# A change to a kernel

A Trainium2 kernel in raw Bass. Each change is traced through the code before it is run; then its result is given, and at the end why.

## The inputs

From the reference program:

~~~python
kernel_name = 'mk_recurrent_d1_jaxref_r4_e9a0b2'
~~~

The reference program's inputs, by name, type and shape:

~~~text
L0_attn_x: float32 [4, 1024, 256]
L0_attn_W_in: float32 [8, 1024, 256]
L0_attn_conv_w: float32 [8, 512, 4]
L0_attn_conv_b: float32 [8, 512]
L0_attn_W_x: float32 [8, 48, 512]
L0_attn_W_dt: float32 [8, 512, 16]
L0_attn_b_dt: float32 [8, 512]
L0_attn_A_log: float32 [8, 512, 16]
L0_attn_D_par: float32 [8, 512]
L0_attn_W_out: float32 [8, 256, 512]
L0_ffn_Wr: float32 [256, 8]
L0_ffn_W1: float32 [8, 256, 1024]
L0_ffn_b1: float32 [8, 1024]
L0_ffn_W2: float32 [8, 1024, 256]
L0_ffn_b2: float32 [8, 256]
~~~

## The kernel

This version passes the check below. Parts that the changes do not touch are left out, as marked.

~~~python
from contextlib import ExitStack
import numpy as np
# ... lines 3 to 8 stand in the diff
P = 128
LAYERS, BATCH, SEQ, D = 8, 4, 1024, 256
INNER, STATES, TAPS, RANK = 512, 16, 4, 16
TOK = BATCH * SEQ
T = 512
TC = T // P
CB = INNER // P
DB = D // P
HALVES = SEQ // T
ITERS = LAYERS * BATCH
UPL = BATCH * HALVES
# ... lines 20 to 25 stand in the diff
ON_GPSIMD = [2, 5, 7, 10, 13]
ON_VECTOR = [n for n in range(STATES) if n not in ON_GPSIMD]
NV, NG = len(ON_VECTOR), len(ON_GPSIMD)
COL_A = 0
COL_W = COL_A + CB * STATES
COL_CB = COL_W + CB * TAPS
COL_DT = COL_CB + CB
# ... lines 33 to 36 left out
FRONT_BANKS = 3
assert FRONT % FRONT_BANKS == 0
FRONT_ACT, FRONT_VEC = FRONT - CB, CB
BACK = CB + DB
SCAN_0 = CB
DBU_0 = 2 * CB
HT_0 = 2 * TC
BACK_0 = BACK * UPL
def act_reads(U, item):
# ... lines 46 to 113 stand in the diff
        sem = lambda name: ctx.enter_context(nc.semaphore(name))
        w_in_sb = sb("w_in_sb", [P, DB, 2 * INNER])
        w_x_sb = sb("w_x_sb", [P, CB, RANK + 2 * STATES])
        w_dt_sb = sb("w_dt_sb", [RANK, INNER])
        w_out_sb = sb("w_out_sb", [P, CB, D])
        params = sb("params", [P, LAYERS, NPAR])
        cur = [sb(f"cur{h}", [P, NPAR]) for h in range(2)]
        u = [sb(f"u{h}", [P, CB, T]) for h in range(2)]
        zs = [sb(f"zs{h}", [P, CB, T]) for h in range(2)]
# ... lines 123 to 126 left out
        alive = sb("alive", [P, T])
# ... lines 128 to 145 left out
        ps_b = ctx.enter_context(nc.psum_tensor("ps_b", [P, 2, T], F32))
        ps_s = ctx.enter_context(nc.psum_tensor("ps_s", [P, 2, INNER], F32))
        ps_f = ctx.enter_context(nc.psum_tensor("ps_f", [P, FRONT_BANKS, 512], F32))
        ps_k = ctx.enter_context(nc.psum_tensor("ps_k", [P, 512], F32))
        par_in, par_set = sem("par_in"), sem("par_set")
        w_in_in, w_x_in, w_out_in = sem("w_in_in"), sem("w_x_in"), sem("w_out_in")
        front_ready, front_act, front_vec = sem("front_ready"), sem("front_act"), sem("front_vec")
        halo_set, xpad_set, conv_step, conv_done = sem("halo_set"), sem("xpad_set"), sem("conv_step"), sem("conv_done")
        th_set, u_done = sem("th_set"), sem("u_done")
        exp_done, log_done, soft_step = sem("exp_done"), sem("log_done"), sem("soft_step")
        delta_done = sem("delta_done")
        over_part = sem("over_part")
        over_set, over_counted, over_read, dead_set = sem("over_set"), sem("over_counted"), sem("over_read"), sem("dead_set")
        alive_set, alive_out, xm_set = sem("alive_set"), sem("alive_out"), sem("xm_set")
        par_exp, pool_waited = sem("par_exp"), sem("pool_waited")
        cur_set, duB_done, duB_turned, decay_done = sem("cur_set"), sem("duB_done"), sem("duB_turned"), sem("decay_done")
        scanned, state_turned, carried = sem("scanned"), sem("state_turned"), sem("carried")
        yv_added, prod_done, yg_added, y_done = sem("yv_added"), sem("prod_done"), sem("yg_added"), sem("y_done")
        back_ready, back_read, gated_done = sem("back_ready"), sem("back_read"), sem("gated_done")
        block = ctx.enter_context(nc.Block())
# ... lines 166 to 172 left out
        def _(sp):
            sp.dma_start(params[:], par).then_inc(par_in, 16)
            def store_alive(U, h, it):
                sp.wait_ge(alive_set, U + 1)
                sp.dma_start(alive_dram[:, bass.ds((it % BATCH) * SEQ + h * T, T)], alive[0:1, :]).then_inc(alive_out, 16)
            def load_in(layer):
                sp.dma_start(w_in_sb[:], w_in[:, :, bass.ds(layer * 2 * INNER, 2 * INNER)]).then_inc(w_in_in, 16)
            def load_x(layer):
                sp.dma_start(w_x_sb[:], w_x[:, :, bass.ds(layer * (RANK + 2 * STATES), RANK + 2 * STATES)]).then_inc(w_x_in, 16)
                sp.dma_start(w_dt_sb[:], w_dt[:, bass.ds(layer * INNER, INNER)]).then_inc(w_x_in, 16)
            def load_out(layer):
                sp.dma_start(w_out_sb[:], w_out[:, :, bass.ds(layer * D, D)]).then_inc(w_out_in, 16)
            def stores(layer):
                for b in range(BATCH):
                    for h in range(HALVES):
                        store_alive((layer * BATCH + b) * HALVES + h, h, b)
            load_in(0)
            load_x(0)
            load_out(0)
            with sp.Fori(1, LAYERS) as layer:
                stores(layer - 1)
                sp.wait_ge(front_ready, (layer * UPL - 1) * FRONT + Z_IN + CB)
                load_in(layer)
                sp.wait_ge(front_ready, (layer * UPL - 1) * FRONT + DT_IN + CB)
                load_x(layer)
                sp.wait_ge(back_ready, layer * UPL * BACK)
                load_out(layer)
            stores(LAYERS - 1)
            sp.wait_ge(alive_out, 16 * LAYERS * UPL)
        @block.gpsimd
        def _(pool):
            def wait_counted(semaphore, count):
                pool.wait_ge(semaphore, count)
                pool.sem_inc(pool_waited, 1)
            def unit(U, h, it, more):
                for n in range(STATES + 2):
                    if n < STATES:
                        for t in range(TC):
                            if n == 0:
                                wait_counted(front_act, act_reads(U, DU_T + t))
                            if t == 0:
                                wait_counted(duB_turned, U * STATES * CB + CB * n + CB)
                            nc.gpsimd.tensor_scalar(duB[n % 2][:, t, :], duT[:, t, :],
                                                    bc[h][:, t * 2 * STATES + n:t * 2 * STATES + n + 1], 1.0,
                                                    ALU.mult, ALU.mult).then_inc(duB_done, 1)
                    if n - 2 in ON_GPSIMD[1:]:
                        g = ON_GPSIMD.index(n - 2)
                        for t in range(TC):
                            pool.wait_ge(prod_done, U * TC * NG + TC * g + t + 1)
                            if g > 1:
                                pool.wait_ge(yg_added, U * TC * (NG - 1) + TC * (g - 2) + t + 1)
                            nc.gpsimd.tensor_tensor(yg[:, t, :], yg[:, t, :], prod[:, t % 2, :], ALU.add).then_inc(yg_added, 1)
            units(pool, unit)
        @block.scalar
        def _(act):
# ... lines 228 to 244 left out
            def relu_abs(U, h, j):
                bias = cur[h][:, COL_DT + j:COL_DT + j + 1]
# ... lines 247 to 291 left out
            def unit(U, h, it, more):
                for n in range(STATES + 1):
                    if n < STATES:
                        for j in range(CB):
# ... lines 296 to 299 left out
                            nc.scalar.activation(decay[:, j, :], delta[h][:, j, :], ACT.Exp,
                                                 scale=cur[h][:, a:a + 1]).then_inc(decay_done, 1)
# ... lines 302 to 502 left out
        def _(pe):
            def bank(U, item):
                before = item - FRONT_BANKS
# ... lines 506 to 512 left out
            def count_over(U, h):
                pe.wait_ge(over_set, U + 1)
                pe.wait_ge(back_read, BACK_0 + BACK * U - (BACK if h == 1 else 2 * BACK))
                for k in range(DB):
                    last = nc.tensor.matmul(ps_k[:], ones_mat[:], xm[:, k, :], start=(k == 0), stop=(k == DB - 1))
                last.then_inc(over_counted, 1)
            def in_proj(U, h, it, item):
# ... lines 520 to 523 left out
                for k in range(DB):
                    last = nc.tensor.matmul(out, w_in_sb[:, k, item * P:(item + 1) * P],
                                            xm[:, k, :], start=(k == 0), stop=(k == DB - 1))
                last.then_inc(front_ready, 1)
            def dt_raw_proj(U, h, it):
# ... lines 529 to 531 left out
                for k in range(CB):
                    last = nc.tensor.matmul(out[0:RANK, :], w_x_sb[:, k, 0:RANK], u[h][:, k, :],
                                            start=(k == 0), stop=(k == CB - 1))
                last.then_inc(front_ready, 1)
            def bc_proj(U, h):
                out = bank(U, BC_IN)
                for t in range(TC):
                    for k in range(CB):
                        last = nc.tensor.matmul(out[:, t * 2 * STATES:(t + 1) * 2 * STATES],
# ... lines 541 to 547 left out
            def turn_du(U, t):
                pe.wait_ge(delta_done, U + 2)
                out = bank(U, DU_T + t)
                for j in range(CB):
                    last = nc.tensor.transpose(out[:, j * P:(j + 1) * P], du[:, j, t * P:(t + 1) * P], ident[:])
# ... lines 553 to 568 left out
            def turn_duB(U, n, j):
# ... lines 570 to 572 left out
                for t in range(TC):
                    last = nc.tensor.transpose(ps_b[:, j % 2, t * P:(t + 1) * P], duB[n % 2][:, t, j * P:(j + 1) * P], ident[:])
                last.then_inc(duB_turned, 1)
            def turn_state(U, n, t):
# ... lines 577 to 585 left out
                for j in range(CB):
                    last = nc.tensor.transpose(ps_s[:, t % 2, j * P:(j + 1) * P], state[n % 2][:, j, t * P:(t + 1) * P], ident[:])
                last.then_inc(state_turned, 1)
            def turn_y(U, j, counts):
                pe.wait_ge(y_done, TC * U + 2 * TC)
                if j == 0:
                    pe.wait_ge(over_read, counts)
                pe.wait_ge(back_read, BACK_0 + BACK * U + j)
                for t in range(TC):
                    last = nc.tensor.transpose(ps_k[:, t * P:(t + 1) * P], yv[:, t, j * P:(j + 1) * P], ident[:])
                last.then_inc(back_ready, 1)
            def out_proj(U, it, k):
# ... lines 598 to 600 left out
                for j in range(CB):
                    last = nc.tensor.matmul(ps_k[:], w_out_sb[:, j, k * P:(k + 1) * P], gated[:, j, :],
                                            start=(j == 0), stop=(j == CB - 1))
                last.then_inc(back_ready, 1)
            def unit(U, h, it, more):
# ... lines 606 to 629 left out
                if h == 1:
                    for j in range(CB):
                        turn_y(U, j, U + 2 if more else U + 1)
                    for k in range(DB):
                        out_proj(U, it, k)
            pe.sem_inc(duB_turned, DBU_0)
            pe.sem_inc(state_turned, HT_0)
            count_over(0, 0)
            for n in range(STATES + 1):
# ... lines 639 to 696 stand in the diff
                sp.dma_start(xt[s % 2][:], x_v[s]).then_inc(x_in[s % 2], 16)
                if s:
                    sp.wait_ge(final, s)
                    sp.dma_start(out_v[s - 1], gate[(s - 1) % 2][:]).then_inc(stored[(s - 1) % 2], 16)
            sp.wait_ge(final, STEPS)
            sp.dma_start(out_v[STEPS - 1], gate[(STEPS - 1) % 2][:]).then_inc(stored[(STEPS - 1) % 2], 16)
            for i in range(2):
# ... lines 704 to 747 stand in the diff
                    for k in range(DB):
                        c = (i % 2) * D + k * P
                        last = nc.tensor.transpose(ps_h[:, (s % 2) * 2 + i // 2, c:c + P],
                                                   clean[s % 2][:, k, i * P:(i + 1) * P], ident[:])
# ... lines 752 to 815 stand in the diff
                    dve.wait_ge(cleaned, s)
                nc.vector.tensor_tensor(valid[:], src, src, ALU.is_equal)
# ... lines 818 to 824 stand in the diff
                if s + 1 < STEPS:
                    clean_up(s + 1)
                dve.wait_ge(s_turned, s + 1)
                dve.wait_ge(gate_set, TC * (s + 1))
                flat = lambda a: a[:].rearrange("p i d -> p (i d)")
# ... lines 830 to 847 stand in the diff
    a = {name.removeprefix("L0_"): np.asarray(v) for name, v in inputs.items()}
    def blocks(w, n):
        w = w.reshape(w.shape[:-2] + (n, P, w.shape[-1]))
        w = w[None] if w.ndim == 3 else w
        return np.ascontiguousarray(w.transpose(2, 1, 0, 3).reshape(P, n, -1))
    by_channel = lambda v: v.reshape(LAYERS, CB, P, -1).transpose(2, 0, 1, 3).reshape(P, LAYERS, -1)
    arrays = {
        "x": a["attn_x"].reshape(TOK, D),
        "w_in": blocks(a["attn_W_in"].transpose(0, 2, 1), DB),
        "w_x": blocks(a["attn_W_x"].transpose(0, 2, 1), CB),
        "w_dt": a["attn_W_dt"].transpose(2, 0, 1).reshape(RANK, LAYERS * INNER),
        "w_out": blocks(a["attn_W_out"].transpose(0, 2, 1), CB),
        "par": np.concatenate([by_channel(a["attn_" + n]) for n in ("A_log", "conv_w", "conv_b", "b_dt", "D_par")], axis=2),
        "wr": blocks(a["ffn_Wr"], DB),
        "w1": blocks(a["ffn_W1"], DB),
        "b1": a["ffn_b1"].reshape(EXPERTS * FB, P).T,
        "w2": blocks(a["ffn_W2"], FB),
        "b2": a["ffn_b2"].reshape(1, EXPERTS * D),
    }
# ... lines 867 to 873 stand in the diff
    got = run_bass_kernel_spmd(nc, [arrays], core_ids=[0])
    return got.results[0]["out"].reshape(BATCH, SEQ, D)
~~~

## The check

Each version is built for the chip and then run in the instruction-level simulator with its race detector on. The run must end, and the outputs must be finite and agree with the reference within bounds. A version can fail by a data race, a semaphore race, a deadlock, NaN or inf, wrong values, a read of memory that it has not written, or a refusal by the build. The simulator fills memory that was never written with NaN and refuses most reads of bytes that still belong to an earlier tile. The race detector takes semaphore waits and drains, with what follows from them, as order. Queue order serves between TensorE's matmuls and transposes, except in the row-tile case below; on another engine it does not order a compute instruction's write after an earlier compute instruction's read, whatever the distance. It also counts as data races, when nothing orders them, two engines on one PSUM bank and 32-partition quadrant, reads included; two matmuls from different row tiles of one tiling mode into one bank and quadrant; and two Pool instructions in which different Q7 cores both read or both write the same 16 partitions, the cores being counted from each operand's start partition. A wait on an engine's compute instruction covers its earlier compute instructions. Most reads of SBUF or PSUM bytes last written under another tensor's name are refused, padding included.

## Change 1, to the kernel above

~~~diff
--- before.py
+++ after.py
@@ -3,6 +3,7 @@
 import concourse.bass as bass
 from concourse import mybir
 F32 = mybir.dt.float32
+I32 = mybir.dt.int32
 ALU = mybir.AluOpType
 ACT = mybir.ActivationFunctionType
 AX_X = mybir.AxisListType.X
@@ -20,6 +21,8 @@
 EXPERTS, FF = 8, 1024
 FB = FF // P
 NTILE = TOK // P
+BLOCKS = (TOK + EXPERTS * (P - 1)) // P
+CONSTS = 4 + EXPERTS + NTILE + BLOCKS
 EPS = 1e-5
 FLT_MAX = float(np.finfo(np.float32).max)
 LIMIT = 1e7
@@ -46,68 +49,321 @@
     return FRONT_ACT * (U + 1) + item + 1 - (CB if item >= Z_IN + CB else 0)
 def vec_reads(U, j):
     return FRONT_VEC * (U + 1) + j + 1
-def normalise(nc, x, xn_dram, xres, ident):
+def experts(nc, x, xs_dram, ys_dram, wr, w1, b1, w2, b2, xres, ident, slot, pmax):
     with ExitStack() as ctx:
-        sb = lambda name, shape: ctx.enter_context(nc.sbuf_tensor(name, shape, F32))
+        sb = lambda name, shape, dt=F32: ctx.enter_context(nc.sbuf_tensor(name, shape, dt))
         sem = lambda name: ctx.enter_context(nc.semaphore(name))
-        xt = sb("ln_x", [P, NTILE, D])
-        stats = sb("ln_stats", [P, NTILE, nc.vector.BN_STATS_DIM])
-        mv = sb("ln_mv", [P, NTILE, 2])
-        std = sb("ln_std", [P, NTILE])
-        rstd = sb("ln_rstd", [P, NTILE])
-        eps = sb("ln_eps", [P, 1])
-        ps = ctx.enter_context(nc.psum_tensor("ln_ps", [P, 4, 512], F32))
-        x_in, id_set, stats_done, mv_done = sem("x_in"), sem("id_set"), sem("stats_done"), sem("mv_done")
-        eps_set, std_done, rstd_done = sem("eps_set"), sem("std_done"), sem("rstd_done")
-        xn_done, turned, kept, xn_out = sem("xn_done"), sem("turned"), sem("kept"), sem("xn_out")
-        block = ctx.enter_context(nc.Block())
-        @block.sync
-        def _(sp):
-            sp.dma_start(xt[:], x.rearrange("(i p) d -> p i d", p=P)).then_inc(x_in, 16)
-            sp.wait_ge(kept, NTILE)
-            sp.dma_start(xn_dram, xres[:]).then_inc(xn_out, 16)
-            sp.wait_ge(xn_out, 16)
-        @block.gpsimd
-        def _(pool):
-            nc.gpsimd.memset(ident[:], 0.0).then_inc(id_set, 1)
-            pool.wait_ge(id_set, 1)
-            nc.gpsimd.affine_select(out=ident[:], in_=ident[:], compare_op=ALU.not_equal, fill=1.0,
-                                    base=0, pattern=[[-1, P]], channel_multiplier=1).then_inc(id_set, 1)
-        @block.vector
-        def _(dve):
-            nc.vector.memset(eps[:], EPS).then_inc(eps_set, 1)
-            dve.wait_ge(x_in, 16)
-            for i in range(NTILE):
-                nc.vector.bn_stats(stats[:, i, :], xt[:, i, :]).then_inc(stats_done, 1)
-            for i in range(NTILE):
-                dve.wait_ge(stats_done, i + 1)
-                nc.vector.bn_aggr(mv[:, i, :], stats[:, i, :]).then_inc(mv_done, 1)
-            dve.wait_ge(std_done, 1)
-            nc.vector.reciprocal(rstd[:], std[:]).then_inc(rstd_done, 1)
-            dve.wait_ge(rstd_done, 1)
-            for i in range(NTILE):
-                nc.vector.tensor_scalar(xt[:, i, :], xt[:, i, :], mv[:, i, 0:1], rstd[:, i:i + 1],
-                                        ALU.subtract, ALU.mult).then_inc(xn_done, 1)
-        @block.scalar
-        def _(act):
-            act.wait_ge(eps_set, 1)
-            act.wait_ge(mv_done, NTILE)
-            nc.scalar.activation(std[:], mv[:, :, 1], ACT.Sqrt, bias=eps[:, 0:1]).then_inc(std_done, 1)
-            for i in range(NTILE):
-                act.wait_ge(turned, i + 1)
-                nc.scalar.activation(xres[:, :, i * P:(i + 1) * P],
-                                     ps[:, i % 4, 0:D].rearrange("p (k t) -> p k t", k=DB),
-                                     ACT.Copy).then_inc(kept, 1)
-        @block.tensor
-        def _(pe):
-            pe.wait_ge(id_set, 2)
-            for i in range(NTILE):
-                pe.wait_ge(xn_done, i + 1)
-                if i >= 4:
-                    pe.wait_ge(kept, i - 3)
-                for k in range(DB):
-                    last = nc.tensor.transpose(ps[:, i % 4, k * P:(k + 1) * P], xt[:, i, k * P:(k + 1) * P], ident[:])
-                last.then_inc(turned, 1)
+        w1_sb = sb("w1_sb", [P, EXPERTS, DB, FF])
+        w2_sb = sb("w2_sb", [P, EXPERTS, FB, D])
+        b1_sb = sb("b1_sb", [P, EXPERTS * FB])
+        b2_sb = sb("b2_sb", [1, EXPERTS * D])
+        wr_sb = sb("wr_sb", [P, DB, EXPERTS])
+        block_of = sb("block_of", [P, BLOCKS], I32)
+        ones_row = sb("ones_row", [1, P])
+        x_in, id_set, early_in, late_in = sem("x_in"), sem("id_set"), sem("early_in"), sem("late_in")
+        small_in, moved, nothing_set, cleared = sem("small_in"), sem("moved"), sem("nothing_set"), sem("cleared")
+        xt = w2_sb[:, EXPERTS // 2:].rearrange("p e f d -> p (e f d)").rearrange("p (i d) -> p i d", d=D)
+        with ExitStack() as inner:
+            sb = lambda name, shape, dt=F32: inner.enter_context(nc.sbuf_tensor(name, shape, dt))
+            sem = lambda name: inner.enter_context(nc.semaphore(name))
+            stats = sb("ln_stats", [P, NTILE, nc.vector.BN_STATS_DIM])
+            mv = sb("ln_mv", [P, NTILE, 2])
+            std = sb("ln_std", [P, NTILE])
+            rstd = sb("ln_rstd", [P, NTILE])
+            eps = sb("ln_eps", [P, 1])
+            before = sb("before", [P, P])
+            nothing = sb("nothing", [P, D])
+            ones = sb("ones", [P, P])
+            step = sb("step", [P, EXPERTS, NTILE])
+            block_no = sb("block_no", [P, BLOCKS, EXPERTS])
+            order = sb("order", [P, NTILE, EXPERTS])
+            prob = sb("prob", [P, NTILE, EXPERTS])
+            mark = sb("mark", [P, NTILE, EXPERTS])
+            chosen = sb("chosen", [P, EXPERTS, NTILE])
+            best = sb("best", [P, NTILE])
+            total = sb("total", [P, NTILE])
+            upto = sb("upto", [P, EXPERTS, NTILE])
+            place = sb("place", [P, EXPERTS, NTILE])
+            over = sb("over", [P, EXPERTS, NTILE])
+            blocks = sb("blocks", [P, EXPERTS])
+            ends = sb("ends", [P, EXPERTS])
+            starts = sb("starts", [P, EXPERTS])
+            past = sb("past", [P, BLOCKS, EXPERTS])
+            of_block = sb("of_block", [P, BLOCKS])
+            ps = inner.enter_context(nc.psum_tensor("ln_ps", [P, 4, 512], F32))
+            ps_r = inner.enter_context(nc.psum_tensor("ps_r", [P, 512], F32))
+            ps_w = inner.enter_context(nc.psum_tensor("ps_w", [P, 512], F32))
+            ps_n = inner.enter_context(nc.psum_tensor("ps_n", [P, 512], F32))
+            stats_done, mv_done, eps_set, std_done, rstd_done = sem("stats_done"), sem("mv_done"), sem("eps_set"), sem("std_done"), sem("rstd_done")
+            xn_done, turned, kept = sem("xn_done"), sem("turned"), sem("kept")
+            const_set, routed, rs, rexp = sem("const_set"), sem("routed"), sem("rs"), sem("rexp")
+            chosen_set, ranked, ds, slot_set = sem("chosen_set"), sem("ranked"), sem("ds"), sem("slot_set")
+            block = inner.enter_context(nc.Block())
+            @block.sync
+            def _(sp):
+                sp.dma_start(xt, x.rearrange("(i p) d -> p i d", p=P)).then_inc(x_in, 16)
+                sp.wait_ge(nothing_set, 1)
+                sp.dma_start(xs_dram.rearrange("(b p) d -> p b d", p=P),
+                             nothing[:].unsqueeze(1).to_broadcast([P, BLOCKS, D])).then_inc(cleared, 16)
+                sp.dma_start(wr_sb[:], wr).then_inc(small_in, 16)
+                sp.dma_start(b1_sb[:], b1).then_inc(small_in, 16)
+                sp.dma_start(b2_sb[:], b2).then_inc(small_in, 16)
+                for e in range(EXPERTS):
+                    sp.dma_start(w1_sb[:, e], w1[:, :, e * FF:(e + 1) * FF]).then_inc(early_in, 16)
+                for e in range(EXPERTS // 2):
+                    sp.dma_start(w2_sb[:, e], w2[:, :, e * D:(e + 1) * D]).then_inc(early_in, 16)
+            @block.gpsimd
+            def _(pool):
+                nc.gpsimd.memset(nothing[:], 0.0).then_inc(nothing_set, 1)
+                nc.gpsimd.memset(ident[:], 0.0).then_inc(id_set, 1)
+                nc.gpsimd.memset(before[:], 1.0).then_inc(const_set, 1)
+                nc.gpsimd.memset(ones[:], 1.0).then_inc(const_set, 1)
+                nc.gpsimd.memset(ones_row[:], 1.0).then_inc(const_set, 1)
+                pool.wait_ge(id_set, 1)
+                nc.gpsimd.affine_select(out=ident[:], in_=ident[:], compare_op=ALU.not_equal, fill=1.0,
+                                        base=0, pattern=[[-1, P]], channel_multiplier=1).then_inc(id_set, 1)
+                pool.wait_ge(const_set, 1)
+                nc.gpsimd.affine_select(out=before[:], in_=before[:], compare_op=ALU.is_gt, fill=0.0,
+                                        base=0, pattern=[[1, P]], channel_multiplier=-1).then_inc(const_set, 1)
+                for e in range(EXPERTS):
+                    nc.gpsimd.memset(order[:, :, e:e + 1], float(EXPERTS - e)).then_inc(const_set, 1)
+                for i in range(NTILE):
+                    nc.gpsimd.memset(step[:, :, i:i + 1], float(i * P)).then_inc(const_set, 1)
+                for b in range(BLOCKS):
+                    nc.gpsimd.memset(block_no[:, b, :], float(b)).then_inc(const_set, 1)
+                pool.wait_ge(slot_set, 1)
+                pool.wait_ge(cleared, 16)
+                for i in range(NTILE):
+                    nc.gpsimd.indirect_dma_start(out=xs_dram, out_offset=bass.IndirectOffsetOnAxis(slot[:, i:i + 1], 0),
+                                                 in_=xt[:, i, :], in_offset=None).then_inc(moved, 16)
+            @block.vector
+            def _(dve):
+                nc.vector.memset(eps[:], EPS).then_inc(eps_set, 1)
+                dve.wait_ge(x_in, 16)
+                for i in range(NTILE):
+                    nc.vector.bn_stats(stats[:, i, :], xt[:, i, :]).then_inc(stats_done, 1)
+                for i in range(NTILE):
+                    dve.wait_ge(stats_done, i + 1)
+                    nc.vector.bn_aggr(mv[:, i, :], stats[:, i, :]).then_inc(mv_done, 1)
+                dve.wait_ge(std_done, 1)
+                nc.vector.reciprocal(rstd[:], std[:]).then_inc(rstd_done, 1)
+                dve.wait_ge(rstd_done, 1)
+                for i in range(NTILE):
+                    nc.vector.tensor_scalar(xt[:, i, :], xt[:, i, :], mv[:, i, 0:1], rstd[:, i:i + 1],
+                                            ALU.subtract, ALU.mult).then_inc(xn_done, 1)
+                logits = ps_r[:, 0:NTILE * EXPERTS].rearrange("p (i e) -> p i e", e=EXPERTS)
+                per_token = lambda a: a[:].unsqueeze(2).to_broadcast([P, NTILE, EXPERTS])
+                dve.wait_ge(routed, 1)
+                nc.vector.tensor_reduce(best[:], logits, AX_X, ALU.max).then_inc(rs, 1)
+                dve.wait_ge(rs, 1)
+                nc.vector.tensor_tensor(prob[:], logits, per_token(best), ALU.subtract).then_inc(rs, 1)
+                dve.wait_ge(rexp, 1)
+                nc.vector.tensor_reduce(total[:], prob[:], AX_X, ALU.add).then_inc(rs, 1)
+                dve.wait_ge(rs, 3)
+                nc.vector.reciprocal(total[:], total[:]).then_inc(rs, 1)
+                dve.wait_ge(rs, 4)
+                nc.vector.tensor_tensor(prob[:], prob[:], per_token(total), ALU.mult).then_inc(rs, 1)
+                dve.wait_ge(rs, 5)
+                nc.vector.tensor_reduce(pmax[:], prob[:], AX_X, ALU.max).then_inc(rs, 1)
+                dve.wait_ge(rs, 6)
+                nc.vector.tensor_tensor(mark[:], prob[:], per_token(pmax), ALU.is_ge).then_inc(rs, 1)
+                dve.wait_ge(rs, 7)
+                dve.wait_ge(const_set, CONSTS)
+                nc.vector.tensor_tensor(mark[:], mark[:], order[:], ALU.mult).then_inc(rs, 1)
+                dve.wait_ge(rs, 8)
+                nc.vector.tensor_reduce(best[:], mark[:], AX_X, ALU.max).then_inc(rs, 1)
+                dve.wait_ge(rs, 9)
+                nc.vector.tensor_tensor(chosen[:].rearrange("p e i -> p i e"), mark[:], per_token(best),
+                                        ALU.is_equal).then_inc(chosen_set, 1)
+                counts = ps_n[:, 0:EXPERTS * NTILE].rearrange("p (e i) -> p e i", e=EXPERTS)
+                ranks = ps_w[:, 0:EXPERTS * NTILE].rearrange("p (e i) -> p e i", e=EXPERTS)
+                per_expert = lambda a: a.unsqueeze(2).to_broadcast([P, EXPERTS, NTILE])
+                dve.wait_ge(ranked, 2)
+                for e in range(EXPERTS):
+                    nc.vector.tensor_tensor_scan(upto[:, e, :], ones[:, 0:NTILE], ps_n[:, e * NTILE:(e + 1) * NTILE],
+                                                 0.0, ALU.mult, ALU.add).then_inc(ds, 1)
+                dve.wait_ge(ds, EXPERTS)
+                nc.vector.tensor_tensor(over[:], step[:], per_expert(upto[:, :, NTILE - 1]), ALU.is_lt).then_inc(ds, 1)
+                nc.vector.tensor_tensor(place[:], upto[:], counts, ALU.subtract).then_inc(ds, 1)
+                dve.wait_ge(ds, EXPERTS + 2)
+                nc.vector.tensor_reduce(blocks[:], over[:], AX_X, ALU.add).then_inc(ds, 1)
+                nc.vector.tensor_tensor(place[:], place[:], ranks, ALU.add).then_inc(ds, 1)
+                dve.wait_ge(ds, EXPERTS + 4)
+                nc.vector.tensor_tensor_scan(ends[:], ones[:, 0:EXPERTS], blocks[:], 0.0, ALU.mult, ALU.add).then_inc(ds, 1)
+                dve.wait_ge(ds, EXPERTS + 5)
+                nc.vector.tensor_tensor(starts[:], ends[:], blocks[:], ALU.subtract).then_inc(ds, 1)
+                nc.vector.tensor_tensor(past[:], block_no[:], ends[:].unsqueeze(1).to_broadcast([P, BLOCKS, EXPERTS]), ALU.is_ge).then_inc(ds, 1)
+                dve.wait_ge(ds, EXPERTS + 7)
+                nc.vector.tensor_reduce(of_block[:], past[:], AX_X, ALU.add).then_inc(ds, 1)
+                nc.vector.scalar_tensor_tensor(place[:], per_expert(starts[:]), float(P), place[:], ALU.mult, ALU.add).then_inc(ds, 1)
+                dve.wait_ge(ds, EXPERTS + 9)
+                nc.vector.tensor_tensor(place[:], place[:], chosen[:], ALU.mult).then_inc(ds, 1)
+                nc.vector.tensor_scalar(block_of[:], of_block[:], float(EXPERTS - 1), None, ALU.min).then_inc(ds, 1)
+                dve.wait_ge(ds, EXPERTS + 11)
+                nc.vector.tensor_reduce(total[:], place[:].rearrange("p e i -> p i e"), AX_X, ALU.add).then_inc(ds, 1)
+                dve.wait_ge(ds, EXPERTS + 12)
+                nc.vector.tensor_copy(slot[:], total[:]).then_inc(slot_set, 1)
+            @block.scalar
+            def _(act):
+                act.wait_ge(eps_set, 1)
+                act.wait_ge(mv_done, NTILE)
+                nc.scalar.activation(std[:], mv[:, :, 1], ACT.Sqrt, bias=eps[:, 0:1]).then_inc(std_done, 1)
+                for i in range(NTILE):
+                    act.wait_ge(turned, i + 1)
+                    nc.scalar.activation(xres[:, :, i * P:(i + 1) * P],
+                                         ps[:, i % 4, 0:D].rearrange("p (k t) -> p k t", k=DB),
+                                         ACT.Copy).then_inc(kept, 1)
+                act.wait_ge(rs, 2)
+                nc.scalar.activation(prob[:], prob[:], ACT.Exp).then_inc(rexp, 1)
+            @block.tensor
+            def _(pe):
+                def logits(i):
+                    pe.wait_ge(kept, i + 1)
+                    for k in range(DB):
+                        last = nc.tensor.matmul(ps_r[:, i * EXPERTS:(i + 1) * EXPERTS], xres[:, k, i * P:(i + 1) * P],
+                                                wr_sb[:, k, :], start=(k == 0), stop=(k == DB - 1))
+                    return last
+                pe.wait_ge(id_set, 2)
+                pe.wait_ge(small_in, 48)
+                for i in range(NTILE):
+                    pe.wait_ge(xn_done, i + 1)
+                    if i >= 4:
+                        pe.wait_ge(kept, i - 3)
+                    for k in range(DB):
+                        last = nc.tensor.transpose(ps[:, i % 4, k * P:(k + 1) * P], xt[:, i, k * P:(k + 1) * P], ident[:])
+                    last.then_inc(turned, 1)
+                    if i >= 4:
+                        logits(i - 4)
+                for i in range(NTILE - 4, NTILE):
+                    last = logits(i)
+                last.then_inc(routed, 1)
+                pe.wait_ge(chosen_set, 1)
+                pe.wait_ge(const_set, CONSTS)
+                flat = chosen[:].rearrange("p e i -> p (e i)")
+                nc.tensor.matmul(ps_n[:, 0:EXPERTS * NTILE], ones[:], flat, start=True, stop=True).then_inc(ranked, 1)
+                nc.tensor.matmul(ps_w[:, 0:EXPERTS * NTILE], before[:], flat, start=True, stop=True).then_inc(ranked, 1)
+        with ExitStack() as inner:
+            sb = lambda name, shape, dt=F32: inner.enter_context(nc.sbuf_tensor(name, shape, dt))
+            sem = lambda name: inner.enter_context(nc.semaphore(name))
+            xb = sb("xb", [P, 4, D])
+            xT = sb("xT", [P, 2, DB, P])
+            raw = sb("raw", [P, FF])
+            hid = sb("hid", [P, 2, FB, P])
+            yb = sb("yb", [P, 4, D])
+            ps_x = inner.enter_context(nc.psum_tensor("ps_x", [P, 512], F32))
+            ps_h = inner.enter_context(nc.psum_tensor("ps_h", [P, 2, 512], F32))
+            ps_t = inner.enter_context(nc.psum_tensor("ps_t", [P, FB, P], F32))
+            ps_o = inner.enter_context(nc.psum_tensor("ps_o", [P, 2, 512], F32))
+            xb_in, yb_out = [sem(f"xb_in{k}") for k in range(4)], [sem(f"yb_out{k}") for k in range(4)]
+            x_turned, xT_set, up_ready, raw_set = sem("x_turned"), sem("xT_set"), sem("up_ready"), sem("raw_set")
+            raw_turned, hid_set, down_ready, yb_set = sem("raw_turned"), sem("hid_set"), sem("down_ready"), sem("yb_set")
+            block = inner.enter_context(nc.Block())
+            @block.sync
+            def _(sp):
+                sp.wait_ge(moved, 16 * NTILE)
+                def load(b):
+                    if b >= 4:
+                        sp.wait_ge(x_turned, b - 3)
+                    sp.dma_start(xb[:, b % 4, :], xs_dram[b * P:(b + 1) * P, :]).then_inc(xb_in[b % 4], 16)
+                for b in range(3):
+                    load(b)
+                for e in range(EXPERTS // 2, EXPERTS):
+                    sp.dma_start(w2_sb[:, e], w2[:, :, e * D:(e + 1) * D]).then_inc(late_in, 16)
+                for b in range(BLOCKS):
+                    if b + 3 < BLOCKS:
+                        load(b + 3)
+                    sp.wait_ge(yb_set, b + 1)
+                    sp.dma_start(ys_dram[b * P:(b + 1) * P, :], yb[:, b % 4, :]).then_inc(yb_out[b % 4], 16)
+                for k in range(4):
+                    sp.wait_ge(yb_out[k], 16 * len(range(k, BLOCKS, 4)))
+            @block.tensor
+            def _(pe):
+                def turn_x(b):
+                    pe.wait_ge(xb_in[b % 4], 16 * (b // 4) + 16)
+                    if b >= 2:
+                        pe.wait_ge(xT_set, b - 1)
+                    for k in range(DB):
+                        c = (b % 2) * D + k * P
+                        last = nc.tensor.transpose(ps_x[:, c:c + P], xb[:, b % 4, k * P:(k + 1) * P], ident[:])
+                    last.then_inc(x_turned, 1)
+                def up(b, e):
+                    pe.wait_ge(xT_set, b + 1)
+                    if b:
+                        pe.wait_ge(raw_set, 2 * b)
+                    for c in range(2):
+                        for k in range(DB):
+                            last = nc.tensor.matmul(ps_h[:, c, :], xT[:, b % 2, k, :],
+                                                    w1_sb[:, bass.ds(e, 1), k, c * 512:(c + 1) * 512].rearrange("p a f -> p (a f)"),
+                                                    start=(k == 0), stop=(k == DB - 1))
+                        last.then_inc(up_ready, 1)
+                def turn_raw(b):
+                    if b:
+                        pe.wait_ge(hid_set, FB * b)
+                    for f in range(FB):
+                        if f % 4 == 0:
+                            pe.wait_ge(raw_set, 2 * b + f // 4 + 1)
+                        last = nc.tensor.transpose(ps_t[:, f, :], raw[:, f * P:(f + 1) * P], ident[:])
+                    last.then_inc(raw_turned, 1)
+                def down(b, e):
+                    if b >= 2:
+                        pe.wait_ge(yb_set, b - 1)
+                    for f in range(FB):
+                        pe.wait_ge(hid_set, FB * b + f + 1)
+                        nc.tensor.matmul(ps_o[:, b % 2, 0:D], hid[:, b % 2, f, :],
+                                         w2_sb[:, bass.ds(e, 1), f, :].rearrange("p a d -> p (a d)"), start=(f == 0), stop=False)
+                    nc.tensor.matmul(ps_o[:, b % 2, 0:D], ones_row[:], b2_sb[:, bass.ds(e * D, D)],
+                                     start=False, stop=True).then_inc(down_ready, 1)
+                turn_x(0)
+                pe.wait_ge(early_in, 16 * (EXPERTS + EXPERTS // 2))
+                e_up = None
+                for b in range(BLOCKS + 1):
+                    e_down = e_up
+                    if b < BLOCKS:
+                        e_up = nc.tensor.value_load(block_of[0:1, b:b + 1], min_val=0, max_val=EXPERTS - 1)
+                        up(b, e_up)
+                        if b + 1 < BLOCKS:
+                            turn_x(b + 1)
+                    if b == 1:
+                        pe.wait_ge(late_in, 16 * (EXPERTS - EXPERTS // 2))
+                    if b:
+                        down(b - 1, e_down)
+                    if b < BLOCKS:
+                        turn_raw(b)
+            @block.scalar
+            def _(act):
+                act.wait_ge(small_in, 48)
+                for b in range(BLOCKS):
+                    e = nc.scalar.value_load(block_of[0:1, b:b + 1], min_val=0, max_val=EXPERTS - 1)
+                    act.wait_ge(raw_turned, b + 1)
+                    if b >= 2:
+                        act.wait_ge(down_ready, b - 1)
+                    for f in range(FB):
+                        nc.scalar.activation(hid[:, b % 2, f, :], ps_t[:, f, :], ACT.Gelu,
+                                             bias=b1_sb[:, bass.ds(e * FB + f, 1)]).then_inc(hid_set, 1)
+            @block.vector
+            def _(dve):
+                def keep_x(b):
+                    dve.wait_ge(x_turned, b + 1)
+                    if b >= 2:
+                        dve.wait_ge(up_ready, 2 * (b - 1))
+                    nc.vector.tensor_copy(xT[:, b % 2].rearrange("p k t -> p (k t)"), ps_x[:, (b % 2) * D:(b % 2 + 1) * D]).then_inc(xT_set, 1)
+                def keep_y(b):
+                    dve.wait_ge(down_ready, b + 1)
+                    if b >= 4:
+                        dve.wait_ge(yb_out[b % 4], 16 * (b // 4))
+                    nc.vector.tensor_copy(yb[:, b % 4, :], ps_o[:, b % 2, 0:D]).then_inc(yb_set, 1)
+                keep_x(0)
+                for b in range(BLOCKS):
+                    for c in range(2):
+                        dve.wait_ge(up_ready, 2 * b + c + 1)
+                        if b and c == 0:
+                            dve.wait_ge(raw_turned, b)
+                        nc.vector.tensor_copy(raw[:, c * 512:(c + 1) * 512], ps_h[:, c, :]).then_inc(raw_set, 1)
+                    if b + 1 < BLOCKS:
+                        keep_x(b + 1)
+                    if b:
+                        keep_y(b - 1)
+                keep_y(BLOCKS - 1)
 def mamba(nc, w_in, w_x, w_dt, w_out, par, xres, ident, alive_dram):
     with ExitStack() as ctx:
         sb = lambda name, shape: ctx.enter_context(nc.sbuf_tensor(name, shape, F32))
@@ -639,58 +895,28 @@
                 for part in range(2):
                     front(0, 0, n, 0, part)
             units(pe, unit)
-def experts(nc, x, xn_dram, alive_dram, wr, w1, b1, w2, b2, xres, ident, out):
+def finish(nc, x, ys_dram, alive_dram, slot, pmax, xres, ident, out):
     with ExitStack() as ctx:
-        sb = lambda name, shape: ctx.enter_context(nc.sbuf_tensor(name, shape, F32))
+        sb = lambda name, shape, dt=F32: ctx.enter_context(nc.sbuf_tensor(name, shape, dt))
         sem = lambda name: ctx.enter_context(nc.semaphore(name))
         STEPS = TOK // T
-        HB, OB = 4, 4
-        xn = sb("xn", [P, DB, TOK])
-        wr_sb = sb("wr_sb", [P, DB, EXPERTS])
-        w1_sb = [sb(f"w1_{e}", [P, DB, FF]) for e in range(2)]
-        w2_sb = [sb(f"w2_{e}", [P, FB, D]) for e in range(2)]
-        b1_sb = sb("b1_sb", [P, EXPERTS * FB])
-        b2_sb = sb("b2_sb", [1, EXPERTS * D])
-        ones = sb("ones", [1, P])
-        hid = sb("hid", [P, FB, T])
-        acc = sb("acc", [P, NTILE, D])
-        route = [sb(f"route{i}", [P, NTILE, EXPERTS]) for i in range(2)]
-        order = sb("order", [P, NTILE, EXPERTS])
-        chosen = sb("chosen", [P, NTILE, EXPERTS])
-        best = sb("best", [P, NTILE])
-        total = sb("total", [P, NTILE])
-        pmax = sb("pmax", [P, NTILE])
         alive_row = sb("alive_row", [NTILE, P])
-        alive = sb("alive_t", [P, NTILE])
         xt = [sb(f"xt{i}", [P, TC, D]) for i in range(2)]
+        yt = sb("yt", [P, NTILE, D])
         clean = [sb(f"clean{i}", [P, DB, T]) for i in range(2)]
         valid = sb("valid", [P, DB, T])
         gate = [sb(f"gate{i}", [P, TC, D]) for i in range(2)]
-        ps_h = ctx.enter_context(nc.psum_tensor("ps_h", [P, HB, T], F32))
-        ps_o = ctx.enter_context(nc.psum_tensor("ps_o", [P, OB, 512], F32))
-        small_in, xn_in, w_in, x_in, stored = sem("small_in"), sem("xn_in"), [sem("w0_in"), sem("w1_in")], [sem("x0_in"), sem("x1_in")], [sem("stored0"), sem("stored1")]
-        ones_set, acc_set, order_set, routed, rs, rexp = sem("ones_set"), sem("acc_set"), sem("order_set"), sem("routed"), sem("rs"), sem("rexp")
-        hid_ready, hid_set, out_ready, acc_added = sem("hid_ready"), sem("hid_set"), sem("out_ready"), sem("acc_added")
+        ps_a = ctx.enter_context(nc.psum_tensor("ps_a", [P, 512], F32))
+        ps_h = ctx.enter_context(nc.psum_tensor("ps_f4", [P, 4, T], F32))
+        row_in, fetched, x_in, stored = sem("row_in"), sem("fetched"), [sem("x0_in"), sem("x1_in")], [sem("stored0"), sem("stored1")]
+        row_turned, scaled = sem("row_turned"), sem("scaled")
         cleaned, cstep, s_turned, gate_set, final = sem("cleaned"), sem("cstep"), sem("s_turned"), sem("gate_set"), sem("final")
         block = ctx.enter_context(nc.Block())
         x_v = x.rearrange("(s i p) d -> s p i d", i=TC, p=P)
         out_v = out.rearrange("(s i p) d -> s p i d", i=TC, p=P)
         @block.sync
         def _(sp):
-            sp.dma_start(xn[:], xn_dram).then_inc(xn_in, 16)
-            sp.dma_start(wr_sb[:], wr).then_inc(small_in, 16)
-            sp.dma_start(alive_row[:], alive_dram.rearrange("a (i p) -> (a i) p", p=P)).then_inc(small_in, 16)
-            sp.dma_start(b1_sb[:], b1).then_inc(small_in, 16)
-            sp.dma_start(b2_sb[:], b2).then_inc(small_in, 16)
-            def load(pair, e):
-                sp.dma_start(w1_sb[e][:], w1[:, :, bass.ds((2 * pair + e) * FF, FF)]).then_inc(w_in[e], 16)
-                sp.dma_start(w2_sb[e][:], w2[:, :, bass.ds((2 * pair + e) * D, D)]).then_inc(w_in[e], 16)
-            load(0, 0)
-            load(0, 1)
-            with sp.Fori(1, EXPERTS // 2) as pair:
-                for e in range(2):
-                    sp.wait_ge(out_ready, (2 * pair + e - 1) * STEPS * TC)
-                    load(pair, e)
+            sp.dma_start(alive_row[:], alive_dram.rearrange("a (i p) -> (a i) p", p=P)).then_inc(row_in, 16)
             for s in range(STEPS):
                 if s >= 2:
                     sp.wait_ge(final, s - 1)
@@ -704,44 +930,15 @@
                 sp.wait_ge(stored[i], 16 * STEPS // 2)
         @block.gpsimd
         def _(pool):
-            nc.gpsimd.memset(ones[:], 1.0).then_inc(ones_set, 1)
-            nc.gpsimd.memset(acc[:], 0.0).then_inc(acc_set, 1)
-            for e in range(EXPERTS):
-                nc.gpsimd.memset(order[:, :, e:e + 1], float(EXPERTS - e)).then_inc(order_set, 1)
+            for i in range(NTILE):
+                nc.gpsimd.indirect_dma_start(out=yt[:, i, :], out_offset=None, in_=ys_dram,
+                                             in_offset=bass.IndirectOffsetOnAxis(slot[:, i:i + 1], 0)).then_inc(fetched, 16)
         @block.tensor
         def _(pe):
-            pe.wait_ge(xn_in, 16)
-            pe.wait_ge(small_in, 64)
-            pe.wait_ge(ones_set, 1)
-            for i in range(NTILE):
-                for k in range(DB):
-                    last = nc.tensor.matmul(ps_o[:, 0, i * EXPERTS:(i + 1) * EXPERTS], xn[:, k, i * P:(i + 1) * P],
-                                            wr_sb[:, k, :], start=(k == 0), stop=(k == DB - 1))
-            last = nc.tensor.transpose(ps_o[:, 1, 0:NTILE], alive_row[:], ident[0:NTILE, 0:NTILE])
-            last.then_inc(routed, 1)
-            pe.wait_ge(rs, 1)
-            with pe.Fori(0, EXPERTS // 2) as pair:
-                for e in range(2):
-                    with pe.Fori(0, STEPS) as s:
-                        pe.wait_ge(w_in[e], 32 * pair + 32)
-                        g = (2 * pair + e) * STEPS + s
-                        for f in range(FB):
-                            pe.wait_ge(hid_set, FB * g + f + 1)
-                            for k in range(DB):
-                                last = nc.tensor.matmul(ps_h[:, f % HB, :], w1_sb[e][:, k, f * P:(f + 1) * P],
-                                                        xn[:, k, bass.ds(s * T, T)], start=(k == 0), stop=(k == DB - 1))
-                            last.then_inc(hid_ready, 1)
-                        pe.wait_ge(hid_set, FB * g + FB + HB)
-                        for i in range(TC):
-                            pe.wait_ge(acc_added, TC * g + i + 1 + ACC_0 - OB)
-                            for f in range(FB):
-                                nc.tensor.matmul(ps_o[:, i, 0:D], hid[:, f, i * P:(i + 1) * P], w2_sb[e][:, f, :],
-                                                 start=(f == 0), stop=False)
-                            nc.tensor.matmul(ps_o[:, i, 0:D], ones[:], b2_sb[:, bass.ds((2 * pair + e) * D, D)],
-                                             start=False, stop=True).then_inc(out_ready, 1)
+            pe.wait_ge(row_in, 16)
+            nc.tensor.transpose(ps_a[:, 0:NTILE], alive_row[:], ident[0:NTILE, 0:NTILE]).then_inc(row_turned, 1)
             for s in range(STEPS):
                 pe.wait_ge(cleaned, s + 1)
-                pe.wait_ge(hid_set, FB * EXPERTS * STEPS + HB)
                 if s >= 2:
                     pe.wait_ge(final, s - 1)
                 for i in range(TC):
@@ -752,64 +949,18 @@
                 last.then_inc(s_turned, 1)
         @block.scalar
         def _(act):
-            act.wait_ge(rs, 1)
-            nc.scalar.activation(route[0][:], route[0][:], ACT.Exp).then_inc(rexp, 1)
-            act.wait_ge(small_in, 64)
-            act.sem_inc(hid_set, HB)
-            with act.Fori(0, EXPERTS) as e:
-                with act.Fori(0, STEPS) as s:
-                    for f in range(FB):
-                        act.wait_ge(hid_ready, (e * STEPS + s) * FB + f + 1)
-                        nc.scalar.activation(hid[:, f, :], ps_h[:, f % HB, :], ACT.Gelu,
-                                             bias=b1_sb[:, bass.ds(e * FB + f, 1)]).then_inc(hid_set, 1)
-            act.wait_ge(acc_added, ACC_0 + EXPERTS * NTILE)
-            act.wait_ge(rs, ROUTE_STEPS)
+            act.wait_ge(scaled, 1)
             for s in range(STEPS):
                 if s >= 2:
                     act.wait_ge(stored[s % 2], 16 * (s // 2))
                 for i in range(TC):
                     t = s * TC + i
-                    nc.scalar.activation(gate[s % 2][:, i, :], acc[:, t, :], ACT.Silu, scale=pmax[:, t:t + 1]).then_inc(gate_set, 1)
+                    act.wait_ge(fetched, 16 * NTILE)
+                    nc.scalar.activation(gate[s % 2][:, i, :], yt[:, t, :], ACT.Silu, scale=pmax[:, t:t + 1]).then_inc(gate_set, 1)
         @block.vector
         def _(dve):
-            over = lambda a: a[:].unsqueeze(2).to_broadcast([P, NTILE, EXPERTS])
-            logits = ps_o[:, 0, 0:NTILE * EXPERTS].rearrange("p (i e) -> p i e", e=EXPERTS)
-            dve.wait_ge(routed, 1)
-            nc.vector.tensor_copy(alive[:], ps_o[:, 1, 0:NTILE])
-            nc.vector.tensor_reduce(best[:], logits, AX_X, ALU.max).then_inc(cstep, 1)
-            dve.wait_ge(cstep, 1)
-            nc.vector.tensor_tensor(route[0][:], logits, over(best), ALU.subtract).then_inc(rs, 1)
-            dve.wait_ge(rexp, 1)
-            nc.vector.tensor_reduce(total[:], route[0][:], AX_X, ALU.add).then_inc(rs, 1)
-            dve.wait_ge(rs, 2)
-            nc.vector.reciprocal(total[:], total[:]).then_inc(rs, 1)
-            dve.wait_ge(rs, 3)
-            nc.vector.tensor_tensor(route[0][:], route[0][:], over(total), ALU.mult).then_inc(rs, 1)
-            dve.wait_ge(rs, 4)
-            nc.vector.tensor_reduce(pmax[:], route[0][:], AX_X, ALU.max).then_inc(rs, 1)
-            dve.wait_ge(rs, 5)
-            nc.vector.tensor_tensor(route[1][:], route[0][:], over(pmax), ALU.is_ge).then_inc(rs, 1)
-            dve.wait_ge(rs, 6)
-            dve.wait_ge(order_set, EXPERTS)
-            nc.vector.tensor_tensor(route[1][:], route[1][:], order[:], ALU.mult).then_inc(rs, 1)
-            dve.wait_ge(rs, 7)
-            nc.vector.tensor_reduce(best[:], route[1][:], AX_X, ALU.max).then_inc(rs, 1)
-            dve.wait_ge(rs, 8)
-            nc.vector.tensor_tensor(chosen[:], route[1][:], over(best), ALU.is_equal).then_inc(rs, 1)
-            dve.wait_ge(small_in, 64)
-            nc.vector.tensor_tensor(pmax[:], pmax[:], alive[:], ALU.mult).then_inc(rs, 1)
-            dve.wait_ge(rs, ROUTE_STEPS)
-            dve.wait_ge(acc_set, 1)
-            dve.sem_inc(acc_added, ACC_0)
-            with dve.Fori(0, EXPERTS) as e:
-                with dve.Fori(0, STEPS) as s:
-                    for i in range(TC):
-                        a = acc[:, bass.ds(s * TC + i, 1), :].rearrange("p a d -> p (a d)")
-                        dve.wait_ge(out_ready, (e * STEPS + s) * TC + i + 1)
-                        dve.wait_ge(acc_added, (e * STEPS + s) * TC + i + 1)
-                        nc.vector.scalar_tensor_tensor(
-                            a, ps_o[:, i, 0:D], chosen[:, bass.ds(s * TC + i, 1), bass.ds(e, 1)].rearrange("p a e -> p (a e)"),
-                            a, ALU.mult, ALU.add).then_inc(acc_added, 1)
+            dve.wait_ge(row_turned, 1)
+            nc.vector.tensor_tensor(pmax[:], pmax[:], ps_a[:, 0:NTILE], ALU.mult).then_inc(scaled, 1)
             def clean_up(s):
                 src = xres[:, :, s * T:(s + 1) * T]
                 if s:
@@ -818,7 +969,7 @@
                 if s >= 2:
                     dve.wait_ge(s_turned, s - 1)
                 nc.vector.tensor_scalar(clean[s % 2][:], src, -FLT_MAX, FLT_MAX, ALU.max, ALU.min).then_inc(cstep, 1)
-                dve.wait_ge(cstep, s + 2 + max(s - 1, 0))
+                dve.wait_ge(cstep, s + 1 + max(s - 1, 0))
                 nc.vector.tensor_tensor(clean[s % 2][:], clean[s % 2][:], valid[:], ALU.mult).then_inc(cleaned, 1)
             clean_up(0)
             for s in range(STEPS):
@@ -830,18 +981,18 @@
                 nc.vector.tensor_tensor(flat(gate[s % 2]), flat(gate[s % 2]),
                                         ps_h[:, (s % 2) * 2:(s % 2) * 2 + 2, :].rearrange("p b c -> p (b c)"),
                                         ALU.mult).then_inc(cstep, 1)
-                dve.wait_ge(cstep, min(s + 2, STEPS) + s + 2)
+                dve.wait_ge(cstep, min(s + 2, STEPS) + s + 1)
                 dve.wait_ge(x_in[s % 2], 16 * (s // 2 + 1))
                 nc.vector.tensor_tensor(gate[s % 2][:], gate[s % 2][:], xt[s % 2][:], ALU.add).then_inc(final, 1)
-ACC_0 = NTILE
-ROUTE_STEPS = 10
-def program(nc, x, w_in, w_x, w_dt, w_out, par, wr, w1, b1, w2, b2, xn_dram, alive_dram, out):
+def program(nc, x, w_in, w_x, w_dt, w_out, par, wr, w1, b1, w2, b2, xs_dram, ys_dram, alive_dram, out):
     with ExitStack() as ctx:
         xres = ctx.enter_context(nc.sbuf_tensor("xres", [P, DB, TOK], F32))
         ident = ctx.enter_context(nc.sbuf_tensor("ident", [P, P], F32))
-        normalise(nc, x, xn_dram, xres, ident)
+        slot = ctx.enter_context(nc.sbuf_tensor("slot", [P, NTILE], I32))
+        pmax = ctx.enter_context(nc.sbuf_tensor("pmax", [P, NTILE], F32))
+        experts(nc, x, xs_dram, ys_dram, wr, w1, b1, w2, b2, xres, ident, slot, pmax)
         mamba(nc, w_in, w_x, w_dt, w_out, par, xres, ident, alive_dram)
-        experts(nc, x, xn_dram, alive_dram, wr, w1, b1, w2, b2, xres, ident, out)
+        finish(nc, x, ys_dram, alive_dram, slot, pmax, xres, ident, out)
 def kernel(**inputs):
     import concourse.bacc as bacc
     from concourse.bass_utils import run_bass_kernel_spmd
@@ -867,7 +1018,8 @@
     arrays = {name: np.ascontiguousarray(v) for name, v in arrays.items()}
     nc = bacc.Bacc("TRN2", target_bir_lowering=False, num_devices=1)
     args = [nc.dram_tensor(name, v.shape, F32, kind="ExternalInput").ap() for name, v in arrays.items()]
-    args.append(nc.dram_tensor("xn_dram", (P, DB, TOK), F32, kind="Internal").ap())
+    args.append(nc.dram_tensor("xs_dram", (BLOCKS * P, D), F32, kind="Internal").ap())
+    args.append(nc.dram_tensor("ys_dram", (BLOCKS * P, D), F32, kind="Internal").ap())
     args.append(nc.dram_tensor("alive_dram", (1, TOK), F32, kind="Internal").ap())
     args.append(nc.dram_tensor("out", (TOK, D), F32, kind="ExternalOutput").ap())
     program(nc, *args)
~~~

### Trace

**1. The diff in order.**
- `I32`, `BLOCKS`, `CONSTS` are added. BLOCKS = (4096+1016)//128 = 39 and CONSTS = 4+8+32+39 = 83.
- `normalise` becomes `experts`. Phase one does norm, routing, slots and a scatter to `xs_dram`; phase two runs 39 blocks of FFN into `ys_dram`. `xt` is a view of `w2_sb[:, 4:]`.
- The old `experts` becomes `finish`: gather into `yt`, scale `pmax`, Silu, cleanup, output. Its `cstep` counts drop by one.
- `program` holds `slot` and `pmax` throughout. `xs_dram` and `ys_dram` replace `xn_dram`.

**2. Space.** Outer tensors: w1 65536, w2 65536, b1 256, b2 8192, wr 64, block_of 156, ones_row 512, giving 140252 bytes. xres 32768, ident 512, slot and pmax 256 bring 173788. Phase two adds xb 4096, xT 2048, raw 4096, hid 8192, yb 4096, giving 196316. The Trainium skill's usable space is about 208 KiB, and phase one's small tensors are below 17 KB. PSUM takes 4+1+1+1 = 7 banks in phase one, 1+2+2+2 = 7 in phase two, and 5 in `finish`. `mamba` grows by 256 bytes; its total cannot be formed from the printed lines.

**3. The `xt` view.** Four experts × 8 × 256 = 8192 elements, equal to 32 × 256. Early loads write `w2_sb[:, e]` only for e 0..3. Could a late load overwrite rows that a scatter still reads? SP first does `sp.wait_ge(moved, 16 * NTILE)`, the full 512 over 32 DMAs. The PE transposes of `xt` precede `routed`, on which slot computation depends. Closed.

**4. Pool constants.** `const_set` gets before 1, ones 2, ones_row 3, affine_select 4, then 8, 32 and 39 increments: 83. `wait_ge(const_set, 1)` covers the memset of `before`; `ident` has its own wait on `id_set`. The select keeps 1 where m − p > 0, so `before[k, m]` is 1 for k < m: the strict rank when used as the stationary operand.

**5. DVE routing chain.** `rs`: best 1, prob 2, (ACT exp on rs 2), total 3, reciprocal 4, prob 5, pmax 6, mark 7, mark×order 8, best 9. Each dependent read has the matching wait, and `order` is behind `dve.wait_ge(const_set, CONSTS)`. Is the rewrite of `best` ordered after its earlier read? The read is the rs 2 instruction and `dve.wait_ge(rs, 8)` covers it. `chosen` is one-hot because order values are distinct and positive.

**6. Logits.** `logits(i)` waits `kept` i+1. Each eight-column group in `ps_r` ends before the next start clears the bank's bits, so finished data stays. `routed` is on the last matmul, and DVE reads the bank only after it. `wr_sb` is behind `small_in` 48, the full total of three DMAs.

**7. Slots.** Counts and ranks go to separate banks; `ranked` 2 is awaited. Scans bring `ds` to 8; over 9, place 10; blocks 11, place+ranks 12; ends 13; starts 14, past 15; of_block 16, place+128·starts 17; masked place 18, block_of 19; total 20. The waits are 8, 10, 12, 13, 15, 17, 19, 20, matching E+2 through E+12. Only one PSUM input occurs per instruction. Steps below n_e number ceil(n_e/128), at most 32. Can the block sum exceed 39? The bound is 5112/128, rounded down to 39, so every slot is inside `xs_dram`. Unused blocks get expert 8, clipped to 7, within `max_val`.

**8. Scatter.** The zero fill needs `nothing_set` and Pool waits `cleared` 16 before scattering. Slots are distinct, which meets the Trainium skill's DMA warning about repeated destinations in one scatter; between scatters too the rows differ. Whether the race detector resolves indirect rows or takes the whole tensor is not visible in the printed lines, and is a residual risk. Padding rows are zero, hence written and finite.

**9. Shared bank `ps_x`.** Both halves are in one bank, so can `turn_x(b + 1)` write while `keep_x(b)` reads the other half? Its own wait only asks `xT_set` ≥ b, which would permit it. But PE first executes `up(b)`, whose `pe.wait_ge(xT_set, b + 1)` means `keep_x(b)` is done. At b=0: `keep_x(0)` gives 1, up(0), turn_x(1). At b=20: 21, then turn_x(21). At b=37: 38, then turn_x(38). Closed by that line in `up`.

**10. Other phase-two buffers.** `ps_h`: up(b) waits `raw_set` 2b. `raw`: DVE waits `raw_turned` b before overwriting. `ps_t`: PE waits `hid_set` 8b; ACT waits `raw_turned` b+1, after all eight transposes, so neither bank is shared. `hid[b%2]`: ACT waits `down_ready` b−1, meaning down(b−2). `ps_o[b%2]`: down(b) waits `yb_set` b−1, meaning keep_y(b−2). `xT[b%2]`: DVE waits `up_ready` 2(b−1). `xb`: load(b) waits `x_turned` b−3, the old slot's reader. `yb`: `yb_out[b%4]` 16·(b//4), one transfer per slot semaphore.

**11. Progress.** b=0: up(0) needs `xT_set` 1 from keep_x(0), turn_x(1) needs load(1), turn_raw(0) needs raw 2. b=1: up(1) needs `xT_set` 2, posted by DVE before any keep_y; down(0) needs hid 8, from turn_raw(0) in the previous trip; `late_in` 64 needs only `moved`. b=20: DVE does raw(20), keep_x(21), keep_y(19); PE does up(20), turn_x(21), down(19), turn_raw(20), with load(21) issued in SP's trip 18. The last trip, b=39, runs down(38) with `e_down`, then keep_y(38) and the last store. No cycle.

**12. Dynamic operands.** The token-major `ps_h` product, its transpose, per-channel Gelu bias and down product have matching shapes: 128×512, 128×128, 128×1, 128×256. The K=1 bias matmul adds b2 with start=False. `block_of` is int32, completed before `slot_set` through the wait on ds 19, and read in the next Block. How Block exit orders engines is in the builder, not in a printed line.

**13. `finish` counts.** First clean_up: cstep 1, wait 1. clean_up(1): 2, wait 2. s=0 multiply: 3, wait 3. clean_up(2): 4, wait 4. s=6: 8+7 = 15, wait 15. s=7: 16, wait 16. The removed early increment is fully accounted for.

**14. `finish` data.** All 39 blocks of `ys_dram` are stored and each `yb_out` awaited. `yt` is read after `fetched` 512. `pmax` is multiplied in place after `row_turned` and read after `scaled`. Token order (i p) matches `x_v`. `ps_a` has its own bank; `ps_h` reuse is held by `final`. The removed hid, acc and ROUTE_STEPS waits guarded buffers that no longer exist.

**15. Weighing.** No printed line yields a certain fault. The riskiest new access is the write by `turn_x(b + 1)` into the bank that `keep_x(b)` reads, closed by `pe.wait_ge(xT_set, b + 1)` in `up`. Residual doubts are the indirect DMAs, register loads on PE, and `mamba`'s unseen space total. The forecast is a pass.

Verdict before the run: it passes the check (chance of passing: 77 in 100).

### Result

The version passed the check. It also gave the right result on a Trainium2 chip.

## Why change 1 passed

A near version produced NaN or inf:

~~~text
NonfiniteError: xs_dram has 23808 nan elements, 72.65625%
~~~

From that version to this one:

~~~diff
--- before.py
+++ after.py
@@ -62,5 +62,5 @@
         ones_row = sb("ones_row", [1, P])
         x_in, id_set, early_in, late_in = sem("x_in"), sem("id_set"), sem("early_in"), sem("late_in")
-        small_in, moved = sem("small_in"), sem("moved")
+        small_in, moved, nothing_set, cleared = sem("small_in"), sem("moved"), sem("nothing_set"), sem("cleared")
         xt = w2_sb[:, EXPERTS // 2:].rearrange("p e f d -> p (e f d)").rearrange("p (i d) -> p i d", d=D)
         with ExitStack() as inner:
@@ -73,4 +73,5 @@
             eps = sb("ln_eps", [P, 1])
             before = sb("before", [P, P])
+            nothing = sb("nothing", [P, D])
             ones = sb("ones", [P, P])
             step = sb("step", [P, EXPERTS, NTILE])
@@ -102,4 +103,7 @@
             def _(sp):
                 sp.dma_start(xt, x.rearrange("(i p) d -> p i d", p=P)).then_inc(x_in, 16)
+                sp.wait_ge(nothing_set, 1)
+                sp.dma_start(xs_dram.rearrange("(b p) d -> p b d", p=P),
+                             nothing[:].unsqueeze(1).to_broadcast([P, BLOCKS, D])).then_inc(cleared, 16)
                 sp.dma_start(wr_sb[:], wr).then_inc(small_in, 16)
                 sp.dma_start(b1_sb[:], b1).then_inc(small_in, 16)
@@ -111,4 +115,5 @@
             @block.gpsimd
             def _(pool):
+                nc.gpsimd.memset(nothing[:], 0.0).then_inc(nothing_set, 1)
                 nc.gpsimd.memset(ident[:], 0.0).then_inc(id_set, 1)
                 nc.gpsimd.memset(before[:], 1.0).then_inc(const_set, 1)
@@ -128,4 +133,5 @@
                     nc.gpsimd.memset(block_no[:, b, :], float(b)).then_inc(const_set, 1)
                 pool.wait_ge(slot_set, 1)
+                pool.wait_ge(cleared, 16)
                 for i in range(NTILE):
                     nc.gpsimd.indirect_dma_start(out=xs_dram, out_offset=bass.IndirectOffsetOnAxis(slot[:, i:i + 1], 0),
~~~

Expert segments are padded to whole 128-row blocks. The scatter writes exactly 4096 of the 39 × 128 = 4992 rows of `xs_dram`, so 896 rows receive no token, yet phase two loads every block whole with `xs_dram[b * P:(b + 1) * P, :]`.

The near version lacks all of the zero fill: `nothing`, its memset, the broadcast DMA and the `cleared` wait. Its message counts 23808 NaN elements. That is 93 rows × 256, and 72.65625% of 128 × 256. The sizes fit one block load with 35 rows filled by tokens; which block is not named. The deciding rule comes from the check: memory never written holds NaN.

Here `sp.wait_ge(nothing_set, 1)` orders the memset before the fill. `pool.wait_ge(cleared, 16)` orders the whole fill before the first scatter, so zeros cannot land on token rows. The Trainium skill states that only the full increment of 16 means all data has landed and that queues do not order DMAs. Phase two then waits for `moved` at 16 × 32 = 512. A version with the fill but without the `cleared` wait is not run.

In phase two, `pe.wait_ge(xT_set, b + 1)` in `up` keeps `turn_x(b + 1)` off the `ps_x` bank while `keep_x(b)` reads it.

The trace in hindsight. The forecast was right. Step 8 decided it: fill, `cleared`, scatter, "Padding rows are zero, hence written and finite", though step 15 ranked the `ps_x` access as riskiest.

Step 14 is false in "The removed hid, acc and ROUTE_STEPS waits guarded buffers that no longer exist". `act.wait_ge(rs, ROUTE_STEPS)` guarded `pmax`, which still exists; `act.wait_ge(scaled, 1)` now does that job.

The pass settles for the checker the doubts about indirect rows, the registers from `value_load` and `mamba`'s space, whose buffers are partly left out. Step 12 left the order at Block exit to the builder.

To carry over. When rows are scattered into padded blocks that are later loaded whole, count the rows no scatter reaches, find who writes them, and check that the fill's full completion is awaited before the first scatter.
